# A change to a kernel

A Trainium2 kernel in raw Bass. Each change is traced through the code before it is run; then its result is given, and at the end why.

## The inputs

From the reference program:

~~~python
kernel_name = 'mk_adj_preln_d2_adj_512_a17071'
_drawn_inputs = setup_inputs
def setup_inputs(seed: int = 0):
    np.random.seed(seed)
    _w = jnp.asarray
    def _rec_inputs():
        import jax
        import jax.numpy as jnp
        _gk = jax.random.key(seed)
        x = -0.0002928 + 1 * jax.random.normal(jax.random.fold_in(_gk, 1), (32, 512, 512), jnp.float32)
        _a = jax.random.bernoulli(jax.random.fold_in(_gk, 2), 0.015625, (512, 512))
        _a = jnp.logical_or(_a, jnp.eye(512, dtype=bool))
        _af = _a.astype(jnp.float32)
        adj = _af
        return x, adj
    x, adj = _rec_inputs()
    def _L0_gnn_setup():
        import jax, jax.numpy as jnp
        import numpy as np
        B, N, D = (4, 2048, 512)
        H, HD = (8, 64)
        key = jax.random.key(seed)
        ks = jax.random.split(key, 6)
        x = jax.random.normal(ks[0], (B, N, D), dtype=jnp.float32)
        adj = (jax.random.uniform(ks[1], (N, N)) < 0.1).astype(jnp.float32)
        adj = jnp.maximum(adj, jnp.eye(N, dtype=jnp.float32))
        s = 0.02
        Wq = jax.random.normal(ks[2], (D, H * HD), dtype=jnp.float32) * s
        Wk = jax.random.normal(ks[3], (D, H * HD), dtype=jnp.float32) * s
        Wv = jax.random.normal(ks[4], (D, H * HD), dtype=jnp.float32) * s
        bq = jnp.zeros((H * HD,), dtype=jnp.float32)
        bk = jnp.zeros((H * HD,), dtype=jnp.float32)
        bv = jnp.zeros((H * HD,), dtype=jnp.float32)
        return {'x': x, 'adj': adj, 'Wq': Wq, 'bq': bq, 'Wk': Wk, 'bk': bk, 'Wv': Wv, 'bv': bv}
    _L0_gnn_all = _L0_gnn_setup()
    _L0_gnn_in = {k: v for k, v in _L0_gnn_all.items() if k in ('Wq', 'bq', 'Wk', 'bk', 'Wv', 'bv', )}
    del _L0_gnn_all
    def _L1_gnn_setup():
        import jax, jax.numpy as jnp
        import numpy as np
        B, N, F_IN, F_OUT = (16, 2048, 512, 512)
        key = jax.random.key(seed)
        k1, k2, k3 = jax.random.split(key, 3)
        x = jax.random.normal(k1, (B, N, F_IN), dtype=jnp.float32)
        adj = jax.random.uniform(k2, (N, N), dtype=jnp.float32)
        bound = np.sqrt(6.0 / F_OUT)
        weight = jax.random.uniform(k3, (F_IN, F_OUT), dtype=jnp.float32, minval=-bound, maxval=bound)
        bias = jnp.zeros((F_OUT,), dtype=jnp.float32)
        return {'x': x, 'adj': adj, 'weight': weight, 'bias': bias}
    _L1_gnn_all = _L1_gnn_setup()
    _L1_gnn_in = {k: v for k, v in _L1_gnn_all.items() if k in ('weight', 'bias', )}
    del _L1_gnn_all
    return {
        "x": x,
        "adj": adj,
        "L0_gnn_Wq": _L0_gnn_in["Wq"],
        "L0_gnn_bq": _L0_gnn_in["bq"],
        "L0_gnn_Wk": _L0_gnn_in["Wk"],
        "L0_gnn_bk": _L0_gnn_in["bk"],
        "L0_gnn_Wv": _L0_gnn_in["Wv"],
        "L0_gnn_bv": _L0_gnn_in["bv"],
        "L1_gnn_weight": _L1_gnn_in["weight"],
        "L1_gnn_bias": _L1_gnn_in["bias"],
    }
def setup_inputs(seed=0):
    import zlib
    import numpy as np
    out = dict(_drawn_inputs(seed))
    spreads = {'L0_gnn_bq': (0.0, 0.8),
     'L0_gnn_bk': (0.0, 0.8),
     'L0_gnn_bv': (0.0, 0.1),
     'L1_gnn_bias': (0.0, 0.1)}
    factors = {'L0_gnn_Wq': 8.0, 'L0_gnn_Wk': 8.0}
    for name, (base, spread) in spreads.items():
        noise = np.random.default_rng([zlib.crc32(name.encode()), seed]).standard_normal(out[name].shape)
        drawn = base * np.exp(spread * noise) if base else spread * noise
        out[name] = jnp.asarray(drawn.astype(out[name].dtype))
    for name, factor in factors.items():
        out[name] = (out[name] * factor).astype(out[name].dtype)
    return out
~~~

## The kernel

This version passes the check below. Parts that the changes do not touch are left out, as marked.

~~~python
from contextlib import ExitStack
import concourse.bass as bass
from concourse import mybir
BATCH, TOK, DIM = 32, 512, 512
HEADS, HD = 8, 64
P = 128
TB = TOK // P
CB = DIM // P
PAIRS = HEADS // 2
GB = HEADS * TB
EPS = 1e-5
HI, LO = 0, 1
TERMS = ((HI, HI), (HI, LO), (LO, HI))
SCALE = HD ** -0.5
MASKED = 1e9
F32 = mybir.dt.float32
F32R = mybir.dt.float32r
ALU = mybir.AluOpType
ACT = mybir.ActivationFunctionType
AX_X = mybir.AxisListType.X
ORDER = (
    ("K", 1, 0), ("Q", 1, 0), ("K", 2, 0), ("V", 2, 0), ("Q", 2, 0), ("V", 3, 0), ("K", 3, 0), ("Q", 3, 0),
# ... lines 23 to 26 left out
PARTS = (3, 3, 2, 3, 2, 3, 2, 3, 2, 2, 2, 3, 3, 3, 2, 2,
         3, 2, 3, 2, 3, 2, 3, 3, 3, 3, 3, 3, 3, 3, 3, 2)
X1_STATS = ((1, 1), (1, 1), (1, 1), (1, 2))
X1_APPLY = ((1, 3), (2, 0), (2, 0), (2, 1))
X1_HI = ((2, 0), (2, 1), (2, 1), (2, 2))
X1_LO = ((2, 1), (2, 2), (2, 2), (2, 3))
X_STATS = ((0, 0), (0, 0), (0, 0), (0, 3))
X_APPLY = ((3, 1), (3, 1), (3, 2), (3, 2))
BEFORE = tuple(("X", c, 0) for c in range(CB)) + tuple(("A", m, 0) for m in range(TB)) + (
    ("K", 0, 0), ("Q", 0, 0), ("V", 0, 0), ("V", 1, 0))
AFTER = tuple(("G", i, -1) for i in range(CB)) + tuple(("L", n, -1) for n in range(TB))
def parts(group):
    return (None,) if group[0] in "XA" else tuple(range(4))
def quarters(first, last):
    run = [("V", 0, 0), ("V", 1, 0)]
    flat = []
# ... lines 43 to 51 left out
def soon(todo, h, q):
    return todo[h][q][:1] if todo[h][q] and todo[h][q][0][4] else []
def late(todo, h, q):
    return todo[h][q][len(soon(todo, h, q)):]
def straight(names, before):
    run = list(before)
    out = []
    for g in names:
        out += [(g, len(run) % 2, run[-2], c, c == parts(g)[-1]) for c in parts(g)]
        run.append(g)
    return out
def gnn_layers(nc, x, adj, wq, bq, wk, bk, wv, bv, w1, b1, out):
    with ExitStack() as ctx:
        def sb(name, shape, dt=F32):
            return ctx.enter_context(nc.sbuf_tensor(name, shape, dt))
        def bank(name):
            return ctx.enter_context(nc.psum_tensor(name, [P, 512], F32))
        def sem(name):
            return ctx.enter_context(nc.semaphore(name))
        WK = sb("WK", [P, 2, CB, DIM], F32R)
        WQ = sb("WQ", [P, 2, CB, DIM], F32R)
        WV = sb("WV", [P, 2, CB, DIM], F32R)
        W1 = sb("W1", [P, 2, CB, DIM], F32R)
        AT = sb("AT", [P, 2, TB, TOK], F32R)
        mask = sb("mask", [P, TB, TOK])
        bv_rows = sb("bv_rows", [P, DIM])
        b1_rows = sb("b1_rows", [P, DIM])
        bk_cols = sb("bk_cols", [P, PAIRS])
        bq_cols = sb("bq_cols", [P, PAIRS])
        ident = sb("ident", [P, P])
        hn = sb("hn", [P, TB, DIM])
        hT = sb("hT", [P, 2, CB, TOK], F32R)
        QS = sb("QS", [P, 2, 2, TOK], F32R)
        KS = sb("KS", [P, 2, 2, 2, TOK], F32R)
        VS = sb("VS", [P, TB, HEADS, 2, HD], F32R)
        probs = sb("probs", [P, 2, TB, TOK])
        PT = sb("PT", [P, TB, 2, TOK], F32R)
        osum = sb("osum", [P, TB, P])
        acc = sb("acc", [P, TB, DIM])
        res = sb("res", [P, TB, DIM])
# ... lines 92 to 95 left out
        deg = sb("deg", [P, TB])
        dpos = sb("dpos", [P, TB])
        dis = sb("dis", [P, TB])
# ... lines 99 to 103 left out
        o_bank = [bank(f"o_bank{i}") for i in range(2)]
        x_loaded, acc_loaded = sem("x_loaded"), sem("acc_loaded")
        adj_loaded, cols_loaded, rows_loaded = sem("adj_loaded"), sem("cols_loaded"), sem("rows_loaded")
        wk_loaded, wq_loaded, wv_loaded, w1_loaded = (sem(f"w{n}_loaded") for n in "kqv1")
        k_doubled = [sem(f"k_doubled{i}") for i in range(2)]
        res_free = sem("res_free")
        consts_ready, ident_ready, w_hi, w_split = sem("consts_ready"), sem("ident_ready"), sem("w_hi"), sem("w_split")
        w_scaled, bq_scaled = sem("w_scaled"), sem("bq_scaled")
        deg_step, deg_pow, dis_ready, adj_scaled, mask_ready = (
            sem(n) for n in ("deg_step", "deg_pow", "dis_ready", "adj_scaled", "mask_ready"))
        psum_ready = {k: sem(f"{k}_psum") for k in "XAKQVGL"}
        hi_ready = {k: sem(f"{k}_hi") for k in "XAKQVG"}
        done = {k: sem(f"{k}_done") for k in "XAKQVGL"}
        dve_gate = sem("dve_gate")
# ... lines 118 to 122 left out
        h1_hi, h1_done = sem("h1_hi"), sem("h1_done")
# ... lines 124 to 126 left out
        o_turned, rsums_done, att_done, att_added = sem("o_turned"), sem("rsums_done"), sem("att_done"), sem("att_added")
        acc_biased, res_ready = sem("acc_biased"), sem("res_ready")
        def need(eng, s, count):
            if not isinstance(count, int) or count > 0:
                eng.wait_ge(s, count)
        def nth(group, b):
            kind, i, db = group
            return 4 * (b + db) + i + 1
        x_rows = x.rearrange("b (t p) d -> b p t d", p=P)
        out_rows = out.rearrange("b (t p) d -> b p t d", p=P)
        block = ctx.enter_context(nc.Block())
        @block.sync
        def _(sp):
            sp.dma_start(hn[:], x_rows[0]).then_inc(x_loaded, 16)
            sp.dma_start(probs[:, 0], wk.rearrange("(c p) n -> p c n", p=P)).then_inc(wk_loaded, 16)
            sp.dma_start(probs[:, 1], wq.rearrange("(c p) n -> p c n", p=P)).then_inc(wq_loaded, 16)
            sp.dma_start(bk_cols[:], bk.rearrange("(c p) -> p c", p=P), allow_slow_non_contiguous=True).then_inc(cols_loaded, 16)
            sp.dma_start(bq_cols[:], bq.rearrange("(c p) -> p c", p=P), allow_slow_non_contiguous=True).then_inc(cols_loaded, 16)
            sp.dma_start(mask[:], adj.rearrange("(t p) n -> p t n", p=P)).then_inc(adj_loaded, 16)
            sp.dma_start(acc[:], wv.rearrange("(c p) n -> p c n", p=P)).then_inc(wv_loaded, 16)
            sp.dma_start(res[:], w1.rearrange("(c p) n -> p c n", p=P)).then_inc(w1_loaded, 16)
            sp.dma_start(bv_rows[:], bv.partition_broadcast(P)).then_inc(rows_loaded, 16)
            sp.dma_start(b1_rows[:], b1.partition_broadcast(P)).then_inc(res_free, 16)
            def double_k(b, p):
                sp.wait_ge(done["K"], 4 * b + p + 1)
                sp.dma_start(KS[HD:P, p % 2, 0].bitcast(F32), KS[0:HD, p % 2, 0].bitcast(F32)).then_inc(k_doubled[p % 2], 16)
                sp.dma_start(KS[0:HD, p % 2, 1].bitcast(F32), KS[HD:P, p % 2, 1].bitcast(F32)).then_inc(k_doubled[p % 2], 16)
            def load_acc(b):
                for t in range(TB):
                    need(sp, h1_done, TB * (b - 1) + t + 1)
                    sp.dma_start(acc[:, t], x_rows[b, :, t]).then_inc(acc_loaded, 16)
            def store(b):
                for n in range(TB):
                    sp.wait_ge(done["L"], 4 * b + n + 1)
                    sp.dma_start(out_rows[b, :, n], res[:, n]).then_inc(res_free, 16)
            def batch(b, first=False, last=False):
                if not last:
                    sp.wait_ge(psum_ready["X"], CB * (b + 1))
                    sp.dma_start(hn[:], x_rows[b + 1]).then_inc(x_loaded, 16)
                double_k(b, 1)
                double_k(b, 2)
                if not first:
                    load_acc(b)
                double_k(b, 3)
                if not last:
                    double_k(b + 1, 0)
                if not first:
                    store(b - 1)
            sp.wait_ge(w_split, 3)
            load_acc(0)
            double_k(0, 0)
            batch(0, first=True)
            with sp.Fori(1, BATCH - 1) as b:
                batch(b)
            batch(BATCH - 1, last=True)
            store(BATCH - 1)
            sp.wait_ge(res_free, 16 + 16 * TB * BATCH)
        @block.tensor
        def _(pe):
            def product(psum, wide, moving, c, stop, cols=slice(0, 512)):
                for n, (l, r) in enumerate(TERMS):
                    mm = nc.tensor.matmul(psum[:, cols], wide(l), moving(r),
                                          start=(c == 0 and n == 0), stop=(stop and n == 2))
                return mm
            def piece(group, bank, before, c, ends, b):
                kind, i, db = group
                psum = group_bank[bank]
                if not c:
                    if before is not None:
                        pe.wait_ge(done[before[0]], nth(before, b))
                    if kind in "KQV":
                        pe.wait_ge(done["X"], CB * (b + db + 1))
                    elif kind == "X":
                        pe.wait_ge(normed[0], TB * (b + db + 1))
                    elif kind == "A":
                        pe.wait_ge(adj_scaled, 1)
                    elif kind == "G":
                        pe.wait_ge(h1_done, TB * (b + db + 1))
                    elif kind == "L":
                        pe.wait_ge(done["G"], CB * (b + db + 1))
                if kind in "KQ":
                    w = WK if kind == "K" else WQ
                    mm = product(psum, lambda s: w[:, s, c, P * i:P * i + P], lambda s: hT[:, s, c], c, ends)
                elif kind == "V":
                    j = 2 * (i % 2) + c // 2
                    cols = slice(256 * (c // 2), 256 * (c // 2) + 256)
                    for k in (2 * (c % 2), 2 * (c % 2) + 1):
                        mm = product(psum, lambda s: hT[:, s, k, P * j:P * j + P],
                                     lambda s: WV[:, s, k, 256 * (i // 2):256 * (i // 2) + 256], k, k == CB - 1, cols)
                elif kind == "G":
                    mm = product(psum, lambda s: H1[:, s, i, c], lambda s: AT[:, s, c], c, ends)
                elif kind == "L":
                    mm = product(psum, lambda s: H1[:, s, c, i], lambda s: W1[:, s, c], c, ends)
                else:
                    src = hn if kind == "X" else res
                    for t in range(TB):
                        mm = nc.tensor.transpose(psum[:, P * t:P * t + P], src[:, t, P * i:P * i + P], ident[:])
                if ends:
                    mm.then_inc(psum_ready[kind], 1)
            def scores(b, h, i):
                g, pair = GB * b + TB * h + i, h // 2
                if i == 0 and h % 2 == 0:
                    pe.wait_ge(done["Q"], PAIRS * b + pair + 1)
                    pe.wait_ge(k_doubled[pair % 2], 32 * (PAIRS // 2 * b + pair // 2 + 1))
                need(pe, exp_done, g - 1)
                for s in (HI, LO):
                    mm = nc.tensor.matmul(score_bank[i % 2][:], QS[:, pair % 2, h % 2, P * i:P * i + P],
                                          KS[:, pair % 2, h % 2, s], start=(s == HI), stop=(s == LO))
                mm.then_inc(scores_ready, 1)
            def turn(b, h, j):
                k = GB * b + TB * h + j
                if j == 0:
                    pe.wait_ge(exp_done, GB * b + TB * (h + 1))
                need(pe, pt_done, k - 1)
                for i in range(TB):
                    mm = nc.tensor.transpose(turn_bank[j % 2][:, P * i:P * i + P],
                                             probs[:, h % 2, i, P * j:P * j + P], ident[:])
                mm.then_inc(turned, 1)
            def weigh(b, h, j):
                k = GB * b + TB * h + j
                if j == 0:
# ... lines 248 to 251 left out
                    if h % 4 == 0:
                        pe.wait_ge(done["V"], 4 * b + 2 * (h // 4) + 2)
                pe.wait_ge(pt_done, k + 1)
                for s in (HI, LO):
                    mm = nc.tensor.matmul(o_bank[h % 2][:], VS[:, j, h].rearrange("p s d -> p (s d)"), PT[:, j, s],
                                          start=(j == 0 and s == HI), stop=(j == TB - 1 and s == LO))
                mm.then_inc(pv_done, 1)
            def turn_out(b, p):
                pe.wait_ge(o_done, HEADS * b + 2 * p + 2)
                for i in range(TB):
                    mm = nc.tensor.transpose(o_bank[1][:, P * i:P * i + P], osum[:, i], ident[:])
                mm.then_inc(o_turned, 1)
            def batch(b, first=False, last=False):
                todo = quarters(first, last)
                for h in range(HEADS):
                    for q in range(TB):
                        if h + 1 < HEADS:
                            scores(b, h + 1, q)
                        elif not last:
                            scores(b + 1, 0, q)
                        for part in todo[h][q]:
                            piece(*part, b)
                        turn(b, h, q)
                        if q > 1:
                            weigh(b, h, q - 2)
                        elif h > 0:
                            weigh(b, h - 1, q + 2)
                        elif not first:
                            weigh(b - 1, HEADS - 1, q + 2)
                        if q == 3 and h % 2 == 0:
                            if h > 0:
                                turn_out(b, h // 2 - 1)
                            elif not first:
                                turn_out(b - 1, PAIRS - 1)
            pe.wait_ge(ident_ready, 1)
            for part in straight(BEFORE, (None, None)):
                if part[0] in (("K", 0, 0), ("Q", 0, 0), ("V", 0, 0)):
                    pe.wait_ge(w_split, {"K": 1, "Q": 2, "V": 3}[part[0][0]])
                piece(*part, 0)
            for q in range(TB):
                scores(0, 0, q)
            pe.wait_ge(w_split, 4)
            pe.wait_ge(done["A"], TB)
            batch(0, first=True)
            with pe.Fori(1, BATCH - 1) as b:
                batch(b)
            batch(BATCH - 1, last=True)
            weigh(BATCH - 1, HEADS - 1, TB - 2)
            weigh(BATCH - 1, HEADS - 1, TB - 1)
            turn_out(BATCH - 1, PAIRS - 1)
            for part in straight(AFTER, (("L", 2, -2), ("L", 3, -2))):
                piece(*part, BATCH)
        @block.scalar
        def _(act):
            def split_hi(w, raw, s, count):
                act.wait_ge(s, count)
                nc.scalar.copy(w[:, HI], raw).then_inc(w_hi, 1)
            def group_hi(group, bank, before, c, ends, b):
                kind, i, db = group
                psum = group_bank[bank]
                if kind == "L" or not ends:
                    return
                act.wait_ge(psum_ready[kind], nth(group, b))
                if kind in "KQ":
                    need(act, scores_ready, 2 * TB * (PAIRS * (b + db) + i - 1))
                    for e in range(2):
                        rows = slice(HD * e, HD * e + HD)
                        to = KS[rows, i % 2, e, HI] if kind == "K" else QS[rows, i % 2, e]
                        cols = bk_cols if kind == "K" else bq_cols
                        last = nc.scalar.activation(to, psum[rows, :], ACT.Identity, bias=cols[rows, i:i + 1])
                        if e == 0:
                            last.then_inc(hi_ready[kind], 1)
                elif kind == "V":
                    need(act, pv_done, GB * (b + db - 1) + GB // 2 * (i // 2 + 1))
                    j, h = 2 * (i % 2), HEADS // 2 * (i // 2)
                    last = nc.scalar.copy(VS[:, j:j + 2, h:h + 4, HI],
                                          psum[:].rearrange("p (j h d) -> p j h d", j=2, d=HD))
                elif kind == "X":
                    last = nc.scalar.activation(hT[:, HI, i], psum[:], ACT.Relu)
                elif kind == "G":
                    last = nc.scalar.copy(H1[:, HI, i].rearrange("p t n -> p (t n)"), psum[:])
                elif kind == "A":
                    last = nc.scalar.mul(AT[:, HI, i], psum[:], dis[:, i:i + 1])
                last.then_inc(hi_ready[kind], 1)
            def exponent(b, h, i):
                g = GB * b + TB * h + i
                act.wait_ge(masked, g + 1)
                if i == 0:
                    need(act, turned, TB * (HEADS * b + h - 1))
                nc.scalar.activation(probs[:, h % 2, i], score_bank[i % 2][:], ACT.Exp, scale=-1.0,
                                     bias=nmin[:, h, i:i + 1], accum_out=sums[:, h, i:i + 1]).then_inc(exp_done, 1)
            def pt_hi_part(b, h, j):
                k = GB * b + TB * h + j
                act.wait_ge(turned, k + 1)
                need(act, pv_done, k - 3)
                nc.scalar.copy(PT[:, j, HI], turn_bank[j % 2][:]).then_inc(pt_hi, 1)
            def o_lower_half(b, h):
                act.wait_ge(pv_done, GB * b + TB * (h + 1))
                need(act, att_added, PAIRS * b + h // 2)
                rows = slice(HD * (h % 2), HD * (h % 2) + HD)
                nc.scalar.copy(osum[rows].rearrange("p i n -> p (i n)"), o_bank[h % 2][HD:P, :]).then_inc(o_lower, 1)
            def h1_hi_part(b, t):
                act.wait_ge(normed[1], TB * b + t + 1)
                nc.scalar.activation(H1[:, HI, :, t], acc[:, t].rearrange("p (c n) -> p c n", n=P),
                                     ACT.Relu).then_inc(h1_hi, 1)
            def batch(b, first=False, last=False):
                todo = quarters(first, last)
                for h in range(HEADS):
                    for q in range(TB):
                        if q == 2:
                            if h > 0:
                                o_lower_half(b, h - 1)
                            elif not first:
                                o_lower_half(b - 1, HEADS - 1)
                        if q > 0:
                            pt_hi_part(b, h, q - 1)
                        elif h > 0:
                            pt_hi_part(b, h - 1, TB - 1)
                        elif not first:
                            pt_hi_part(b - 1, HEADS - 1, TB - 1)
                        for part in soon(todo, h, q):
                            group_hi(*part, b)
                        for t in range(TB):
                            if not first and X1_HI[t] == (h, q):
                                h1_hi_part(b - 1, t)
                        if h + 1 < HEADS:
                            exponent(b, h + 1, q)
                        elif not last:
                            exponent(b + 1, 0, q)
                        for part in late(todo, h, q):
                            group_hi(*part, b)
            split_hi(WK, probs[:, 0], wk_loaded, 16)
            split_hi(WQ, probs[:, 1], w_scaled, 1)
            split_hi(WV, acc[:], wv_loaded, 16)
            split_hi(W1, res[:], w1_loaded, 16)
            act.wait_ge(bq_scaled, 1)
            act.wait_ge(cols_loaded, 32)
            act.wait_ge(dis_ready, 1)
            for part in straight(BEFORE, (None, None)):
                group_hi(*part, 0)
            act.wait_ge(w_split, 2)
            for q in range(TB):
                exponent(0, 0, q)
            batch(0, first=True)
            with act.Fori(1, BATCH - 1) as b:
                batch(b)
            batch(BATCH - 1, last=True)
            pt_hi_part(BATCH - 1, HEADS - 1, TB - 1)
            o_lower_half(BATCH - 1, HEADS - 1)
            for t in range(TB):
                h1_hi_part(BATCH - 1, t)
            for part in straight(AFTER, (("L", 2, -2), ("L", 3, -2))):
                group_hi(*part, BATCH)
        @block.vector
        def _(dve):
            def split_lo(w, raw, count):
                dve.wait_ge(w_hi, count)
                nc.vector.tensor_tensor(w[:, LO], raw, w[:, HI].bitcast(F32), ALU.subtract).then_inc(w_split, 1)
            def group_lo(group, bank, before, c, ends, b):
                kind, i, db = group
                psum = group_bank[bank]
                if not ends:
                    return
                if kind == "L":
                    dve.wait_ge(psum_ready["L"], nth(group, b))
                    last = nc.vector.tensor_tensor(res[:, i], psum[:], res[:, i], ALU.add)
                elif kind not in "KQ":
                    dve.wait_ge(hi_ready[kind], nth(group, b))
                if kind in "KQ":
                    for e in range(2):
                        dve.wait_ge(hi_ready[kind], 2 * nth(group, b) - 1 + e)
                        rows, other = slice(HD * e, HD * e + HD), slice(HD * (1 - e), HD * (1 - e) + HD)
                        hi = KS[rows, i % 2, e, HI] if kind == "K" else QS[rows, i % 2, e]
                        lo = KS[rows, i % 2, e, LO] if kind == "K" else QS[other, i % 2, e]
                        cols = bk_cols if kind == "K" else bq_cols
                        last = nc.vector.scalar_tensor_tensor(lo, psum[rows, :], cols[rows, i:i + 1],
                                                              hi.bitcast(F32), ALU.add, ALU.subtract)
                elif kind == "V":
                    j, h = 2 * (i % 2), HEADS // 2 * (i // 2)
                    last = nc.vector.tensor_tensor(VS[:, j:j + 2, h:h + 4, LO],
                                                   psum[:].rearrange("p (j h d) -> p j h d", j=2, d=HD),
                                                   VS[:, j:j + 2, h:h + 4, HI].bitcast(F32), ALU.subtract)
                elif kind == "X":
                    last = nc.vector.scalar_tensor_tensor(hT[:, LO, i], psum[:], 0.0, hT[:, HI, i].bitcast(F32),
                                                          ALU.max, ALU.subtract)
                elif kind == "G":
                    last = nc.vector.tensor_tensor(H1[:, LO, i].rearrange("p t n -> p (t n)"), psum[:],
                                                   H1[:, HI, i].rearrange("p t n -> p (t n)").bitcast(F32),
                                                   ALU.subtract)
                elif kind == "A":
                    last = nc.vector.scalar_tensor_tensor(AT[:, LO, i], psum[:], dis[:, i:i + 1],
                                                          AT[:, HI, i].bitcast(F32), ALU.mult, ALU.subtract)
                last.then_inc(done[kind], 1)
            def mask_scores(b, h, i):
                dve.wait_ge(scores_ready, GB * b + TB * h + i + 1)
                nc.vector.sem_inc(dve_gate, 1)
                nc.vector.tensor_tensor_reduce(score_bank[i % 2][:], score_bank[i % 2][:], mask[:, i], 1.0, 3.4e38,
                                               ALU.add, ALU.min, nmin[:, h, i:i + 1]).then_inc(masked, 1)
            def pt_lo_part(b, h, j):
                dve.wait_ge(pt_hi, GB * b + TB * h + j + 1)
                nc.vector.tensor_tensor(PT[:, j, LO], turn_bank[j % 2][:], PT[:, j, HI].bitcast(F32),
                                        ALU.subtract).then_inc(pt_done, 1)
            def o_add(b, h):
                dve.wait_ge(o_lower, HEADS * b + h + 1)
                rows = slice(HD * (h % 2), HD * (h % 2) + HD)
                both = osum[rows].rearrange("p i n -> p (i n)")
                nc.vector.tensor_tensor(both, o_bank[h % 2][0:HD, :], both, ALU.add).then_inc(o_done, 1)
            def invert_sums(b, p):
                dve.wait_ge(exp_done, 2 * TB * (PAIRS * b + p + 1))
                nc.vector.reciprocal(sums[:, 2 * p:2 * p + 2], sums[:, 2 * p:2 * p + 2]).then_inc(rsums_done, 1)
            def normalise_out(b, p):
                dve.wait_ge(rsums_done, PAIRS * b + p + 1)
                dve.wait_ge(o_turned, PAIRS * b + p + 1)
                nc.vector.tensor_tensor(
# ... lines 466 to 469 left out
            def ln_stats(n, b, src, t):
                nc.vector.bn_stats(ln[n]["stats"][:, t], src[:, t]).then_inc(stats_done[n], 1)
            def ln_moments(n, b):
                for t in range(TB):
                    if t == 0:
                        dve.wait_ge(stats_done[n], TB * (b + 1))
                        nc.vector.sem_inc(dve_gate, 1)
                    nc.vector.bn_aggr(ln[n]["mv"][:, t], ln[n]["stats"][:, t]).then_inc(moments_done[n], 1)
                dve.wait_ge(moments_done[n], TB * (b + 1))
                nc.vector.tensor_scalar(ln[n]["var"][:], ln[n]["mv"][:, :, 1], EPS, None, ALU.add).then_inc(var_done[n], 1)
            def ln_apply(n, b, src, t):
                if t == 0:
                    dve.wait_ge(rstd_done[n], b + 1)
                nc.vector.tensor_scalar(src[:, t], src[:, t], ln[n]["mv"][:, t, 0:1], ln[n]["rstd"][:, t:t + 1],
                                        ALU.subtract, ALU.mult).then_inc(normed[n], 1)
            def h1_lo_part(b, t):
                dve.wait_ge(h1_hi, TB * b + t + 1)
                nc.vector.scalar_tensor_tensor(H1[:, LO, :, t], acc[:, t].rearrange("p (c n) -> p c n", n=P), 0.0,
                                               H1[:, HI, :, t].bitcast(F32), ALU.max, ALU.subtract).then_inc(h1_done, 1)
            def batch(b, first=False, last=False):
                todo = quarters(first, last)
                for h in range(HEADS):
                    for q in range(TB):
                        if h + 1 < HEADS:
                            mask_scores(b, h + 1, q)
                        elif not last:
                            mask_scores(b + 1, 0, q)
                        if q > 0:
                            pt_lo_part(b, h, q - 1)
                        elif h > 0:
                            pt_lo_part(b, h - 1, TB - 1)
                        elif not first:
                            pt_lo_part(b - 1, HEADS - 1, TB - 1)
                        for part in soon(todo, h, q):
                            group_lo(*part, b)
                        if q == 2:
                            if h > 0:
                                o_add(b, h - 1)
                            elif not first:
                                o_add(b - 1, HEADS - 1)
                        if h % 2 == 1 and (h > 1 or not first):
                            bb, p = (b, h // 2 - 1) if h > 1 else (b - 1, PAIRS - 1)
                            if q == 0:
                                invert_sums(bb, p)
                                normalise_out(bb, p)
                        if not first:
                            ln_x1(b - 1, h, q)
                        if not last:
                            ln_x(b + 1, h, q)
                        for part in late(todo, h, q):
                            group_lo(*part, b)
            def ln_x1(b, h, q):
                for t in range(TB):
                    if X1_STATS[t] == (h, q):
                        if t == 0:
                            dve.wait_ge(att_added, PAIRS * (b + 1))
                        ln_stats(1, b, acc, t)
                        if t == TB - 1:
                            ln_moments(1, b)
                    if X1_APPLY[t] == (h, q):
                        if t == 0:
                            dve.wait_ge(res_ready, b + 1)
                        ln_apply(1, b, acc, t)
                    if X1_LO[t] == (h, q):
                        h1_lo_part(b, t)
            def ln_x(b, h, q):
                for t in range(TB):
                    if X_STATS[t] == (h, q):
                        if t == 0:
                            dve.wait_ge(x_loaded, 16 * (b + 1))
                        ln_stats(0, b, hn, t)
                        if t == TB - 1:
                            ln_moments(0, b)
                    if X_APPLY[t] == (h, q):
                        ln_apply(0, b, hn, t)
            nc.vector.memset(half[:], -0.5).then_inc(consts_ready, 1)
            dve.wait_ge(x_loaded, 16)
            for t in range(TB):
                ln_stats(0, 0, hn, t)
            ln_moments(0, 0)
            dve.wait_ge(wq_loaded, 16)
            nc.vector.tensor_scalar(probs[:, 1], probs[:, 1], -SCALE, None, ALU.mult).then_inc(w_scaled, 1)
            dve.wait_ge(cols_loaded, 32)
            nc.vector.tensor_scalar(bq_cols[:], bq_cols[:], -SCALE, None, ALU.mult).then_inc(bq_scaled, 1)
            for t in range(TB):
                ln_apply(0, 0, hn, t)
            dve.wait_ge(adj_loaded, 16)
            nc.vector.tensor_reduce(deg[:], mask[:], AX_X, ALU.add).then_inc(deg_step, 1)
            dve.wait_ge(deg_step, 1)
            nc.vector.tensor_scalar(dpos[:], deg[:], 0.0, None, ALU.is_gt).then_inc(deg_step, 1)
            dve.wait_ge(deg_step, 2)
            nc.vector.tensor_scalar(deg[:], deg[:], 1.1754944e-38, None, ALU.max).then_inc(deg_step, 1)
            split_lo(WK, probs[:, 0], 1)
            split_lo(WQ, probs[:, 1], 2)
            split_lo(WV, acc[:], 3)
            split_lo(W1, res[:], 4)
            dve.wait_ge(deg_pow, 1)
            nc.vector.tensor_tensor(dis[:], dis[:], dpos[:], ALU.mult).then_inc(dis_ready, 1)
            dve.wait_ge(dis_ready, 1)
            dve.wait_ge(w_split, 4)
            for t in range(TB):
                last = nc.vector.tensor_scalar(res[:, t], mask[:, t], dis[:, t:t + 1], None, ALU.mult)
            last.then_inc(adj_scaled, 1)
            dve.wait_ge(adj_scaled, 1)
            nc.vector.tensor_scalar(mask[:], mask[:], 0.0, MASKED, ALU.is_equal, ALU.mult).then_inc(mask_ready, 1)
            for part in straight(BEFORE, (None, None)):
                group_lo(*part, 0)
            dve.wait_ge(mask_ready, 1)
            for q in range(TB):
                mask_scores(0, 0, q)
            batch(0, first=True)
            with dve.Fori(1, BATCH - 1) as b:
                batch(b)
            batch(BATCH - 1, last=True)
            pt_lo_part(BATCH - 1, HEADS - 1, TB - 1)
            o_add(BATCH - 1, HEADS - 1)
            invert_sums(BATCH - 1, PAIRS - 1)
            normalise_out(BATCH - 1, PAIRS - 1)
            dve.wait_ge(att_added, PAIRS * BATCH)
            for t in range(TB):
                ln_stats(1, BATCH - 1, acc, t)
            ln_moments(1, BATCH - 1)
            dve.wait_ge(res_ready, BATCH)
            for t in range(TB):
                ln_apply(1, BATCH - 1, acc, t)
            for t in range(TB):
                h1_lo_part(BATCH - 1, t)
            for part in straight(AFTER, (("L", 2, -2), ("L", 3, -2))):
                group_lo(*part, BATCH)
        @block.gpsimd
        def _(pool):
            def rstd(n, b):
                pool.wait_ge(var_done[n], b + 1)
                nc.gpsimd.tensor_tensor(ln[n]["rstd"][:], ln[n]["var"][:], half[:], ALU.pow).then_inc(rstd_done[n], 1)
            def add_bv(b, p):
                if p == 0:
                    pool.wait_ge(acc_loaded, 16 * TB * (b + 1))
                cols = slice(P * p, P * p + P)
                nc.gpsimd.tensor_tensor(acc[:, :, cols], acc[:, :, cols],
                                        bv_rows[:, cols].unsqueeze(1).to_broadcast([P, TB, P]),
                                        ALU.add).then_inc(acc_biased, 1)
            def add_attention(b, p):
                pool.wait_ge(att_done, PAIRS * b + p + 1)
                pool.wait_ge(acc_biased, PAIRS * b + p + 1)
                cols = slice(P * p, P * p + P)
                nc.gpsimd.tensor_tensor(acc[:, :, cols], acc[:, :, cols], osum[:], ALU.add).then_inc(att_added, 1)
            def add_bias(b):
                pool.wait_ge(att_added, PAIRS * (b + 1))
                pool.wait_ge(res_free, 16 + 16 * TB * b)
                nc.gpsimd.tensor_tensor(res[:], acc[:], b1_rows[:].unsqueeze(1).to_broadcast([P, TB, DIM]),
                                        ALU.add).then_inc(res_ready, 1)
            def batch(b, first=False, last=False):
                if not last:
                    rstd(0, b + 1)
                if not first:
                    add_attention(b - 1, PAIRS - 1)
                    add_bias(b - 1)
                    rstd(1, b - 1)
                add_bv(b, 0)
                add_attention(b, 0)
                add_bv(b, 1)
                add_attention(b, 1)
                add_bv(b, 2)
                add_attention(b, 2)
                add_bv(b, 3)
            nc.gpsimd.memset(ident[:], 0.0).then_inc(consts_ready, 1)
            pool.wait_ge(consts_ready, 2)
            nc.gpsimd.affine_select(out=ident[:], in_=ident[:], compare_op=ALU.not_equal, fill=1.0, base=0,
                                    pattern=[[-1, P]], channel_multiplier=1).then_inc(ident_ready, 1)
            rstd(0, 0)
            pool.wait_ge(deg_step, 3)
            nc.gpsimd.tensor_tensor(dis[:], deg[:], half[:], ALU.pow).then_inc(deg_pow, 1)
            pool.wait_ge(rows_loaded, 16)
            batch(0, first=True)
            with pool.Fori(1, BATCH - 1) as b:
                batch(b)
            batch(BATCH - 1, last=True)
            add_attention(BATCH - 1, PAIRS - 1)
            add_bias(BATCH - 1)
            rstd(1, BATCH - 1)
_INS = ['x', 'adj', 'L0_gnn_Wq', 'L0_gnn_bq', 'L0_gnn_Wk', 'L0_gnn_bk', 'L0_gnn_Wv', 'L0_gnn_bv',
        'L1_gnn_weight', 'L1_gnn_bias']
def kernel(**inputs):
    import numpy as _np
    import concourse.bacc as _bacc
# ... lines 655 to 658 left out
    for name in _INS:
        a = _np.ascontiguousarray(inputs[name])
        arrays[f"in_{name}_dram"] = a
        args.append(nc.dram_tensor(f"in_{name}_dram", a.shape, _mybir.dt.from_np(a.dtype), kind="ExternalInput").ap())
    out = nc.dram_tensor("out_dram", (BATCH, TOK, DIM), _mybir.dt.float32, kind="ExternalOutput").ap()
# ... lines 664 to 667 left out
~~~

## The check

Each version is built for the chip and then run in the instruction-level simulator with its race detector on. The run must end, and the outputs must be finite and agree with the reference within bounds. A version can fail by a data race, a semaphore race, a deadlock, NaN or inf, wrong values, a read of memory that it has not written, or a refusal by the build. The simulator fills memory that was never written with NaN and refuses most reads of bytes that still belong to an earlier tile.

## Change 1, to the kernel above

~~~diff
--- before.py
+++ after.py
@@ -32,8 +32,8 @@
 X1_LO = ((2, 1), (2, 2), (2, 2), (2, 3))
 X_STATS = ((0, 0), (0, 0), (0, 0), (0, 3))
 X_APPLY = ((3, 1), (3, 1), (3, 2), (3, 2))
-BEFORE = tuple(("X", c, 0) for c in range(CB)) + tuple(("A", m, 0) for m in range(TB)) + (
-    ("K", 0, 0), ("Q", 0, 0), ("V", 0, 0), ("V", 1, 0))
+BEFORE = tuple(("X", c, 0) for c in range(CB)) + (("K", 0, 0), ("Q", 0, 0)) + tuple(
+    ("A", m, 0) for m in range(TB)) + (("V", 0, 0), ("V", 1, 0))
 AFTER = tuple(("G", i, -1) for i in range(CB)) + tuple(("L", n, -1) for n in range(TB))
 def parts(group):
     return (None,) if group[0] in "XA" else tuple(range(4))
@@ -108,7 +108,7 @@
         k_doubled = [sem(f"k_doubled{i}") for i in range(2)]
         res_free = sem("res_free")
         consts_ready, ident_ready, w_hi, w_split = sem("consts_ready"), sem("ident_ready"), sem("w_hi"), sem("w_split")
-        w_scaled, bq_scaled = sem("w_scaled"), sem("bq_scaled")
+        bq_scaled = sem("bq_scaled")
         deg_step, deg_pow, dis_ready, adj_scaled, mask_ready = (
             sem(n) for n in ("deg_step", "deg_pow", "dis_ready", "adj_scaled", "mask_ready"))
         psum_ready = {k: sem(f"{k}_psum") for k in "XAKQVGL"}
@@ -137,7 +137,8 @@
         block = ctx.enter_context(nc.Block())
         @block.sync
         def _(sp):
-            sp.dma_start(hn[:], x_rows[0]).then_inc(x_loaded, 16)
+            for t in range(TB):
+                sp.dma_start(hn[:, t], x_rows[0, :, t]).then_inc(x_loaded, 16)
             sp.dma_start(probs[:, 0], wk.rearrange("(c p) n -> p c n", p=P)).then_inc(wk_loaded, 16)
             sp.dma_start(probs[:, 1], wq.rearrange("(c p) n -> p c n", p=P)).then_inc(wq_loaded, 16)
             sp.dma_start(bk_cols[:], bk.rearrange("(c p) -> p c", p=P), allow_slow_non_contiguous=True).then_inc(cols_loaded, 16)
@@ -162,6 +163,8 @@
             def batch(b, first=False, last=False):
                 if not last:
                     sp.wait_ge(psum_ready["X"], CB * (b + 1))
+                    if first:
+                        sp.wait_ge(psum_ready["A"], TB)
                     sp.dma_start(hn[:], x_rows[b + 1]).then_inc(x_loaded, 16)
                 double_k(b, 1)
                 double_k(b, 2)
@@ -191,6 +194,12 @@
             def piece(group, bank, before, c, ends, b):
                 kind, i, db = group
                 psum = group_bank[bank]
+                if (kind, i) == ("K", 0):
+                    pe.wait_ge(done["X"], CB * (b + db) + c + 1)
+                elif (kind, i) == ("G", 0):
+                    pe.wait_ge(h1_done, TB * (b + db) + c + 1)
+                elif (kind, i) == ("L", 0):
+                    pe.wait_ge(done["G"], CB * (b + db) + c + 1)
                 if not c:
                     if before is not None:
                         pe.wait_ge(done[before[0]], nth(before, b))
@@ -218,9 +227,8 @@
                 elif kind == "L":
                     mm = product(psum, lambda s: H1[:, s, c, i], lambda s: W1[:, s, c], c, ends)
                 else:
-                    src = hn if kind == "X" else res
                     for t in range(TB):
-                        mm = nc.tensor.transpose(psum[:, P * t:P * t + P], src[:, t, P * i:P * i + P], ident[:])
+                        mm = nc.tensor.transpose(psum[:, P * t:P * t + P], hn[:, t, P * i:P * i + P], ident[:])
                 if ends:
                     mm.then_inc(psum_ready[kind], 1)
             def scores(b, h, i):
@@ -284,15 +292,21 @@
                             elif not first:
                                 turn_out(b - 1, PAIRS - 1)
             pe.wait_ge(ident_ready, 1)
-            for part in straight(BEFORE, (None, None)):
-                if part[0] in (("K", 0, 0), ("Q", 0, 0), ("V", 0, 0)):
-                    pe.wait_ge(w_split, {"K": 1, "Q": 2, "V": 3}[part[0][0]])
+            before = straight(BEFORE, (None, None))
+            for part in before[:-8]:
+                if part[0][0] in "KQ" and not part[3]:
+                    pe.wait_ge(w_split, "KQ".index(part[0][0]) + 1)
                 piece(*part, 0)
-            for q in range(TB):
-                scores(0, 0, q)
+            for n in range(2):
+                scores(0, 0, 2 * n)
+                scores(0, 0, 2 * n + 1)
+                if n == 0:
+                    pe.wait_ge(w_split, 3)
+                for part in before[4 * n - 8:4 * n - 4 or None]:
+                    piece(*part, 0)
+            batch(0, first=True)
             pe.wait_ge(w_split, 4)
             pe.wait_ge(done["A"], TB)
-            batch(0, first=True)
             with pe.Fori(1, BATCH - 1) as b:
                 batch(b)
             batch(BATCH - 1, last=True)
@@ -303,9 +317,9 @@
                 piece(*part, BATCH)
         @block.scalar
         def _(act):
-            def split_hi(w, raw, s, count):
-                act.wait_ge(s, count)
-                nc.scalar.copy(w[:, HI], raw).then_inc(w_hi, 1)
+            def split_hi(w, raw, loaded, scale=1.0):
+                act.wait_ge(loaded, 16)
+                nc.scalar.activation(w[:, HI], raw, ACT.Copy, scale=scale).then_inc(w_hi, 1)
             def group_hi(group, bank, before, c, ends, b):
                 kind, i, db = group
                 psum = group_bank[bank]
@@ -380,18 +394,30 @@
                             exponent(b + 1, 0, q)
                         for part in late(todo, h, q):
                             group_hi(*part, b)
-            split_hi(WK, probs[:, 0], wk_loaded, 16)
-            split_hi(WQ, probs[:, 1], w_scaled, 1)
-            split_hi(WV, acc[:], wv_loaded, 16)
-            split_hi(W1, res[:], w1_loaded, 16)
+            before = straight(BEFORE, (None, None))
+            split_hi(WK, probs[:, 0], wk_loaded)
+            for part in before[:CB]:
+                group_hi(*part, 0)
+            split_hi(WQ, probs[:, 1], wq_loaded, -SCALE)
+            act.wait_ge(adj_loaded, 16)
+            for t in range(TB):
+                nc.scalar.activation(mask[:, t], mask[:, t], ACT.Copy, accum_out=deg[:, t:t + 1]).then_inc(deg_step, 1)
+            act.wait_ge(cols_loaded, 32)
+            for part in before[CB:CB + 4]:
+                group_hi(*part, 0)
+            split_hi(WV, acc[:], wv_loaded)
             act.wait_ge(bq_scaled, 1)
-            act.wait_ge(cols_loaded, 32)
-            act.wait_ge(dis_ready, 1)
-            for part in straight(BEFORE, (None, None)):
+            for part in before[CB + 4:-8]:
+                if part[0] == ("A", 0, 0):
+                    act.wait_ge(dis_ready, 1)
                 group_hi(*part, 0)
             act.wait_ge(w_split, 2)
-            for q in range(TB):
-                exponent(0, 0, q)
+            for n in range(2):
+                exponent(0, 0, 2 * n)
+                exponent(0, 0, 2 * n + 1)
+                for part in before[4 * n - 8:4 * n - 4 or None]:
+                    group_hi(*part, 0)
+            split_hi(W1, res[:], w1_loaded)
             batch(0, first=True)
             with act.Fori(1, BATCH - 1) as b:
                 batch(b)
@@ -404,9 +430,10 @@
                 group_hi(*part, BATCH)
         @block.vector
         def _(dve):
-            def split_lo(w, raw, count):
+            def split_lo(w, raw, count, scale=1.0):
                 dve.wait_ge(w_hi, count)
-                nc.vector.tensor_tensor(w[:, LO], raw, w[:, HI].bitcast(F32), ALU.subtract).then_inc(w_split, 1)
+                nc.vector.scalar_tensor_tensor(w[:, LO], raw, scale, w[:, HI].bitcast(F32), ALU.mult,
+                                               ALU.subtract).then_inc(w_split, 1)
             def group_lo(group, bank, before, c, ends, b):
                 kind, i, db = group
                 psum = group_bank[bank]
@@ -528,7 +555,7 @@
                             ln_moments(1, b)
                     if X1_APPLY[t] == (h, q):
                         if t == 0:
-                            dve.wait_ge(res_ready, b + 1)
+                            dve.wait_ge(res_ready, PAIRS * (b + 1))
                         ln_apply(1, b, acc, t)
                     if X1_LO[t] == (h, q):
                         h1_lo_part(b, t)
@@ -536,47 +563,53 @@
                 for t in range(TB):
                     if X_STATS[t] == (h, q):
                         if t == 0:
-                            dve.wait_ge(x_loaded, 16 * (b + 1))
+                            dve.wait_ge(x_loaded, 16 * TB + 16 * b)
                         ln_stats(0, b, hn, t)
                         if t == TB - 1:
                             ln_moments(0, b)
                     if X_APPLY[t] == (h, q):
                         ln_apply(0, b, hn, t)
             nc.vector.memset(half[:], -0.5).then_inc(consts_ready, 1)
-            dve.wait_ge(x_loaded, 16)
-            for t in range(TB):
+            for t in range(TB):
+                dve.wait_ge(x_loaded, 16 * (t + 1))
                 ln_stats(0, 0, hn, t)
             ln_moments(0, 0)
-            dve.wait_ge(wq_loaded, 16)
-            nc.vector.tensor_scalar(probs[:, 1], probs[:, 1], -SCALE, None, ALU.mult).then_inc(w_scaled, 1)
             dve.wait_ge(cols_loaded, 32)
             nc.vector.tensor_scalar(bq_cols[:], bq_cols[:], -SCALE, None, ALU.mult).then_inc(bq_scaled, 1)
             for t in range(TB):
                 ln_apply(0, 0, hn, t)
-            dve.wait_ge(adj_loaded, 16)
-            nc.vector.tensor_reduce(deg[:], mask[:], AX_X, ALU.add).then_inc(deg_step, 1)
-            dve.wait_ge(deg_step, 1)
+            before = straight(BEFORE, (None, None))
+            split_lo(WK, probs[:, 0], 1)
+            for part in before[:CB]:
+                group_lo(*part, 0)
+            split_lo(WQ, probs[:, 1], 2, -SCALE)
+            dve.wait_ge(deg_step, TB)
             nc.vector.tensor_scalar(dpos[:], deg[:], 0.0, None, ALU.is_gt).then_inc(deg_step, 1)
-            dve.wait_ge(deg_step, 2)
+            dve.wait_ge(deg_step, TB + 1)
             nc.vector.tensor_scalar(deg[:], deg[:], 1.1754944e-38, None, ALU.max).then_inc(deg_step, 1)
-            split_lo(WK, probs[:, 0], 1)
-            split_lo(WQ, probs[:, 1], 2)
-            split_lo(WV, acc[:], 3)
-            split_lo(W1, res[:], 4)
+            for part in before[CB:CB + 4]:
+                group_lo(*part, 0)
             dve.wait_ge(deg_pow, 1)
             nc.vector.tensor_tensor(dis[:], dis[:], dpos[:], ALU.mult).then_inc(dis_ready, 1)
             dve.wait_ge(dis_ready, 1)
-            dve.wait_ge(w_split, 4)
-            for t in range(TB):
-                last = nc.vector.tensor_scalar(res[:, t], mask[:, t], dis[:, t:t + 1], None, ALU.mult)
+            dve.wait_ge(psum_ready["X"], CB)
+            for t in range(TB):
+                last = nc.vector.tensor_scalar(hn[:, t], mask[:, t], dis[:, t:t + 1], None, ALU.mult)
             last.then_inc(adj_scaled, 1)
             dve.wait_ge(adj_scaled, 1)
             nc.vector.tensor_scalar(mask[:], mask[:], 0.0, MASKED, ALU.is_equal, ALU.mult).then_inc(mask_ready, 1)
-            for part in straight(BEFORE, (None, None)):
+            for part in before[CB + 4:CB + 8]:
+                group_lo(*part, 0)
+            split_lo(WV, acc[:], 3)
+            for part in before[CB + 8:-8]:
                 group_lo(*part, 0)
             dve.wait_ge(mask_ready, 1)
-            for q in range(TB):
-                mask_scores(0, 0, q)
+            for n in range(2):
+                mask_scores(0, 0, 2 * n)
+                mask_scores(0, 0, 2 * n + 1)
+                for part in before[4 * n - 8:4 * n - 4 or None]:
+                    group_lo(*part, 0)
+            split_lo(W1, res[:], 4)
             batch(0, first=True)
             with dve.Fori(1, BATCH - 1) as b:
                 batch(b)
@@ -589,7 +622,7 @@
             for t in range(TB):
                 ln_stats(1, BATCH - 1, acc, t)
             ln_moments(1, BATCH - 1)
-            dve.wait_ge(res_ready, BATCH)
+            dve.wait_ge(res_ready, PAIRS * BATCH)
             for t in range(TB):
                 ln_apply(1, BATCH - 1, acc, t)
             for t in range(TB):
@@ -613,17 +646,20 @@
                 pool.wait_ge(acc_biased, PAIRS * b + p + 1)
                 cols = slice(P * p, P * p + P)
                 nc.gpsimd.tensor_tensor(acc[:, :, cols], acc[:, :, cols], osum[:], ALU.add).then_inc(att_added, 1)
-            def add_bias(b):
-                pool.wait_ge(att_added, PAIRS * (b + 1))
-                pool.wait_ge(res_free, 16 + 16 * TB * b)
-                nc.gpsimd.tensor_tensor(res[:], acc[:], b1_rows[:].unsqueeze(1).to_broadcast([P, TB, DIM]),
+            def add_bias(b, p):
+                if p == 0:
+                    pool.wait_ge(res_free, 16 + 16 * TB * b)
+                pool.wait_ge(att_added, PAIRS * b + p + 1)
+                cols = slice(P * p, P * p + P)
+                nc.gpsimd.tensor_tensor(res[:, :, cols], acc[:, :, cols],
+                                        b1_rows[:, cols].unsqueeze(1).to_broadcast([P, TB, P]),
                                         ALU.add).then_inc(res_ready, 1)
             def batch(b, first=False, last=False):
                 if not last:
                     rstd(0, b + 1)
                 if not first:
                     add_attention(b - 1, PAIRS - 1)
-                    add_bias(b - 1)
+                    add_bias(b - 1, PAIRS - 1)
                     rstd(1, b - 1)
                 add_bv(b, 0)
                 add_attention(b, 0)
@@ -632,12 +668,14 @@
                 add_bv(b, 2)
                 add_attention(b, 2)
                 add_bv(b, 3)
+                for p in range(PAIRS - 1):
+                    add_bias(b, p)
             nc.gpsimd.memset(ident[:], 0.0).then_inc(consts_ready, 1)
             pool.wait_ge(consts_ready, 2)
             nc.gpsimd.affine_select(out=ident[:], in_=ident[:], compare_op=ALU.not_equal, fill=1.0, base=0,
                                     pattern=[[-1, P]], channel_multiplier=1).then_inc(ident_ready, 1)
             rstd(0, 0)
-            pool.wait_ge(deg_step, 3)
+            pool.wait_ge(deg_step, TB + 2)
             nc.gpsimd.tensor_tensor(dis[:], deg[:], half[:], ALU.pow).then_inc(deg_pow, 1)
             pool.wait_ge(rows_loaded, 16)
             batch(0, first=True)
@@ -645,7 +683,7 @@
                 batch(b)
             batch(BATCH - 1, last=True)
             add_attention(BATCH - 1, PAIRS - 1)
-            add_bias(BATCH - 1)
+            add_bias(BATCH - 1, PAIRS - 1)
             rstd(1, BATCH - 1)
 _INS = ['x', 'adj', 'L0_gnn_Wq', 'L0_gnn_bq', 'L0_gnn_Wk', 'L0_gnn_bk', 'L0_gnn_Wv', 'L0_gnn_bv',
         'L1_gnn_weight', 'L1_gnn_bias']
~~~

### Trace

1. Hunks in order.
 - `BEFORE` becomes X0-3, K0, Q0, A0-3, V0, V1 (group banks 0/1).
 - Semaphore `w_scaled` is dropped.
 - SP splits the first `hn` load into four DMAs on `x_loaded`.
 - SP `batch` waits `psum_ready["A"]` when first.
 - PE `piece` gains waits on `done["X"]`, `h1_done` and `done["G"]` for i = 0.
 - A transposes read `hn` in place of `res`.
 - The PE prologue interleaves scores with V0/V1, and the waits on `w_split` 4 and `done["A"]` move behind `batch(0)`.
 - `split_hi` takes a scale. The ACT prologue is reordered, and ACT sums `mask` rows into `deg`.
 - `split_lo` becomes a scalar_tensor_tensor.
 - `res_ready` waits become `PAIRS * (b + 1)`, and `x_loaded` waits become `16 * TB + 16 * b`.
 - The DVE prologue is reordered, with scaled adjacency in `hn`.
 - Pool `add_bias` is split into four column blocks, three of them at the end of the same batch; the `deg_step` wait becomes TB + 2.

2. Prologue list arithmetic. `straight` gives one part per X and A and four per K, Q and V: 4 + 4 + 4 + 4 + 4 + 4 = 24. `before[:4]` is X, `[4:8]` K, `[8:12]` Q, `[12:16]` A, `[16:20]` V0, `[20:24]` V1. `4 * n - 8:4 * n - 4 or None` gives -8:-4, then -4:None. Banks alternate: X0 bank 0, K0 bank 0, Q0 bank 1, A0 bank 0 (before K0), A1 bank 1 (before Q0), V0 bank 0 (before A2), V1 bank 1 (before A3). The last two groups are still V0 and V1 with the same parity, so the entry state of `quarters` (body partly left out) is unchanged.

3. Does the first load satisfy its waits properly? SP issues, with nothing between:
 `for t in range(TB): sp.dma_start(hn[:, t], x_rows[0, :, t]).then_inc(x_loaded, 16)`
 DVE runs `dve.wait_ge(x_loaded, 16 * (t + 1))` and then `ln_stats(0, 0, hn, t)`. Trip t = 0 waits for 16, t = 1 for 32, t = 2 for 48, t = 3 for 64. All four DMAs can be in flight together, since SP has no wait between the issues. The Trainium skill's page "DMA: Bandwidth & Descriptors" says a DMA's 16 is a sum of separate engine completions, that completion is not FIFO per issuing engine, and that with two DMAs sharing one semaphore in flight such a wait can pass before the earlier DMA has fully landed. With k = 16 here (128 partitions on both sides), 12 completions of t = 0 plus 4 of t = 1 make 16 while part of `hn[:, 0]` is outstanding. Only the wait for 64 is unambiguous.

4. Do the other shared semaphores use partial counts? `cols_loaded` is awaited only at 32, the total of its two DMAs. `acc_loaded` is awaited at `16 * TB * (b + 1)`, whole batches. `k_doubled` is one semaphore per parity, awaited at multiples of the pair's 32. `res_free` is awaited at 16 + 64b, whole batches. The x loads after the first are one at a time: SP waits `psum_ready["X"]` of b before each, which depends on the DVE having consumed the previous load. For b = 1 the wait is 64 + 16 = 80, the exact total. So the waits for 16, 32 and 48 are the only partial ones, and the diff creates them. They stay open: three waits that different increments can meet.

5. Prologue cycles? ACT order: WK, X, WQ, mask sums, K, WV, Q, A, exp 0-1, V0, exp 2-3, V1, W1. DVE order: WK lo, X lo, WQ lo, deg, K lo, dis, hn, mask, Q lo, WV lo, A lo, mask_scores 0-1, V0, mask_scores 2-3, V1, W1 lo. From ACT, each DVE item needs only items at or before the matching place. SP waits `w_split` 3, then `double_k(0, 0)`, which feeds `scores(0, 0, 0)`; WV lo needs no score. PE A0 waits `done["K"]` 1 and `adj_scaled`; Pool's power needs `deg_step` 6 = four from ACT plus two from DVE. No cycle appears.

6. Is `deg` ordered? ACT increments `deg_step` four times after waiting `adj_loaded`. DVE waits 4, adds one, waits 5, adds one; Pool waits 6. The DVE increments follow a wait for all four ACT increments, so no count is ambiguous. `mask` is rewritten unchanged by ACT before DVE reads it. `accum_out` is already used by `exponent` in the same form. Closed by `dve.wait_ge(deg_step, TB)`.

7. Weights: -SCALE is -0.125, so hi = rounded(raw × -0.125) and lo = raw × -0.125 − hi, the same values as the earlier pre-scaled buffer. `probs[:, 0]` is overwritten only after `act.wait_ge(w_split, 2)`, and `probs[:, 1]` later still. `bq_cols` is read by ACT after `bq_scaled`. `acc` is reloaded after `w_split` 3.

8. `hn` as adjacency buffer: DVE writes after `dve.wait_ge(psum_ready["X"], CB)`, so PE's X reads are over. PE reads after `adj_scaled`. The next load waits `psum_ready["A"]` 4. This closes.

9. Moved PE waits: W1 is used only by L and AT only by G, and the printed G/L lists carry db -1, so batch 0 should hold none; the deciding lines of `quarters` are left out. The added i = 0 waits stand before full waits at c = 0 (`CB * (b + db + 1)` and the like) and are never stronger than them.

10. `add_bias` in the same batch: (0, 0) writes `res` columns while W1 was staged there. It waits `att_added` 1, which follows `att_done` 1 from DVE `normalise_out` (partly left out), placed in batch 0 after `split_lo(W1, res[:], 4)`. VectorE is strict FIFO, so the W1 read is behind. For a middle batch b = 5, p = 0 waits 16 + 320 = 336, all stores of 0..4; `store(4)` stands at the end of SP batch 5 and needs `done["L"]` of batch 4, which does not need Pool's later items. `res_ready` grows by 4 per batch, and DVE waits 4(b + 1), so all four blocks have read `acc` before the in-place apply. At b = 31 the count is 16 + 1984, reached after `store(30)`. Each block's `acc` read waits `att_added`. No fault here.

11. Weighing: the reordering, the `hn` reuse and the split bias close. The remaining fault is step 3: `x_loaded` at 16, 32 and 48 with four unordered DMAs outstanding. It is the first load of the run and structural, independent of data. The values may well come out right in a simulation where the DMAs finish in order, but a detector looking for waits met by different increments would meet it at the first DVE wait. Its data-race face, `bn_stats` reading `hn[:, 0]`, has the same cause and ranks behind. The forecast is a semaphore race, with some chance that completions on one queue are treated as ordered.

Verdict before the run: it fails with a semaphore race (chance of passing: 24 in 100).

### Result

The version failed with a semaphore race.

~~~text
SemaphoreRace: DVE (I-3660) waits for semaphore $100 x_loaded >= 16, which can be met by SP (I-52) (incremented it to 16) and also by SP (I-55) (incremented it to 64): on hardware the wait may pass after either.
~~~

## Trying a fix

Step 3 found it: `x_loaded >= 16` is its first DVE wait; I-52, reaching 16, and I-55, reaching 64, are likely the first and fourth `hn[:, t]` loads. Waits for 32 and 48 share the slip. Each load needs its own semaphore, with later totals reduced by 64.

~~~diff
--- before.py
+++ after.py
@@ -104,4 +104,5 @@
         o_bank = [bank(f"o_bank{i}") for i in range(2)]
         x_loaded, acc_loaded = sem("x_loaded"), sem("acc_loaded")
+        x_first = [sem(f"x_first{t}") for t in range(TB)]
         adj_loaded, cols_loaded, rows_loaded = sem("adj_loaded"), sem("cols_loaded"), sem("rows_loaded")
         wk_loaded, wq_loaded, wv_loaded, w1_loaded = (sem(f"w{n}_loaded") for n in "kqv1")
@@ -139,5 +140,5 @@
         def _(sp):
             for t in range(TB):
-                sp.dma_start(hn[:, t], x_rows[0, :, t]).then_inc(x_loaded, 16)
+                sp.dma_start(hn[:, t], x_rows[0, :, t]).then_inc(x_first[t], 16)
             sp.dma_start(probs[:, 0], wk.rearrange("(c p) n -> p c n", p=P)).then_inc(wk_loaded, 16)
             sp.dma_start(probs[:, 1], wq.rearrange("(c p) n -> p c n", p=P)).then_inc(wq_loaded, 16)
@@ -564,5 +565,5 @@
                     if X_STATS[t] == (h, q):
                         if t == 0:
-                            dve.wait_ge(x_loaded, 16 * TB + 16 * b)
+                            dve.wait_ge(x_loaded, 16 * b)
                         ln_stats(0, b, hn, t)
                         if t == TB - 1:
@@ -572,5 +573,5 @@
             nc.vector.memset(half[:], -0.5).then_inc(consts_ready, 1)
             for t in range(TB):
-                dve.wait_ge(x_loaded, 16 * (t + 1))
+                dve.wait_ge(x_first[t], 16)
                 ln_stats(0, 0, hn, t)
             ln_moments(0, 0)
~~~

Each `x_first[t]` receives one increment of 16, so its wait names one DMA. `x_loaded` now counts only loads of batches 1 to 31, matching `16 * b`; SP orders each behind the previous batch's X transposes. Four semaphores are added, a small risk. The main doubt is a second fault in the reordered prologue or the split `add_bias`, which the first message would have hidden; the trace and a recount find none. Chance of passing: 82 in 100.

The patched version passed the check.

The run confirms that the patched version passes in the simulator; it was not run on a chip. The patch cures the fault: every wait on an `x_first[t]` is met by one DMA's full 16. The four first loads can still be in flight together, and the rest of the change stays. It gives up nothing but the added semaphores. Separate semaphores are not the only cure, although the try says that each load needs its own: a single wait for `x_loaded` at 64 before the first `ln_stats` would also cover all four loads, but it would hold the first statistics until the last load had landed. That form was not run. The other hunks were not tested alone.

## Why change 1 failed

The rule is the one that step 3 takes from the Trainium skill's DMA page: a partial count on a semaphore shared by DMAs in flight names no particular one. A chip could therefore let `bn_stats` read stale `hn[:, 0]`; the page reports such stale reads on trn2 (this kernel not run there). Before the change a single DMA fed the first wait for 16, and SP issued each later load behind `psum_ready["X"]`.

The trace in hindsight. The forecast of a semaphore race was right. Steps 3 and 4 decided it and hold: step 3 found the unwaited issues, and step 4 limited the fault to the waits for 16, 32 and 48.

Step 9's "never stronger than them" holds: for K0, `CB * (b + db) + c + 1` is at most the full `CB * (b + db + 1)`.

Steps 9 and 10 rest partly on `quarters` and `normalise_out`, whose bodies are partly left out. The patched version keeps the reordering, the `hn` reuse and the split `add_bias`, so its pass agrees with steps 5 to 10 in the simulator, without testing each alone.

To carry over. When one DMA is split into several on one semaphore with no wait between the issues, check every wait below the combined total: DMA completions are not ordered, so a partial count names no particular piece. Either give each piece its own semaphore or wait for the combined total before the first read.
